# Two-layer compressed interaction network with embedding gathers and a top MLP

A Trainium2 kernel in raw Bass, and a series of changes to it. Each change is traced through the code, then its result is given.

The batch of 2048 rows runs as 8 iterations of 256 rows; each iteration has 8 chunks of 32 rows, and each chunk has 7 steps. GpSimd gathers the embedding rows, the vector engine splits them into high and low parts, and SP stores the parts to `e_scratch` and spreads them into the two `e_diag` buffers. The tensor engine replicates shifted fields into PSUM, the vector engine multiplies them, and three matmuls per step contract high and low parts into `x1_ps`. `make_g` then forms `G`, and one iteration later the tensor and scalar engines run the second layer and the MLP on it, ending in `y`, which SP stores. The five engine streams are written out by hand and are ordered only by counting semaphores, with ring slots, double buffers and two halves of `G`.

## The inputs

The reference program's inputs, by name, type and shape:

~~~text
dense_ctx: float32 [2048, 16]
ids: int32 [2048, 39]
tbl_0: float32 [1000, 16]
tbl_1: float32 [1000, 16]
tbl_2: float32 [125000, 16]
tbl_3: float32 [12500, 16]
tbl_4: float32 [12500, 16]
tbl_5: float32 [1000, 16]
tbl_6: float32 [125000, 16]
tbl_7: float32 [12500, 16]
tbl_8: float32 [125000, 16]
tbl_9: float32 [12500, 16]
tbl_10: float32 [1000, 16]
tbl_11: float32 [1250, 16]
tbl_12: float32 [125000, 16]
tbl_13: float32 [125000, 16]
tbl_14: float32 [1000, 16]
tbl_15: float32 [12500, 16]
tbl_16: float32 [125000, 16]
tbl_17: float32 [1000, 16]
tbl_18: float32 [1250, 16]
tbl_19: float32 [1250, 16]
tbl_20: float32 [125000, 16]
tbl_21: float32 [125000, 16]
tbl_22: float32 [12500, 16]
tbl_23: float32 [12500, 16]
tbl_24: float32 [1000, 16]
tbl_25: float32 [1000, 16]
tbl_26: float32 [125000, 16]
tbl_27: float32 [1250, 16]
tbl_28: float32 [125000, 16]
tbl_29: float32 [125000, 16]
tbl_30: float32 [12500, 16]
tbl_31: float32 [12500, 16]
tbl_32: float32 [1000, 16]
tbl_33: float32 [125000, 16]
tbl_34: float32 [1000, 16]
tbl_35: float32 [125000, 16]
tbl_36: float32 [12500, 16]
tbl_37: float32 [1000, 16]
tbl_38: float32 [12500, 16]
W_top1: float32 [272, 512]
b_top1: float32 [512]
W_top2: float32 [512, 256]
b_top2: float32 [256]
W_top3: float32 [256, 1]
L0_rec_W0: float32 [128, 1521]
L0_rec_W1: float32 [128, 4992]
~~~

## The kernel

This version passes the check below.

~~~python
import numpy as np
import concourse.bass as bass
from concourse import mybir
from contextlib import ExitStack
F = 39
D = 16
B = 2048
H = 128
SHIFTS = (F + 1) // 2
PER_TILE = 3
KT = -(-SHIFTS // PER_TILE)
ROWS = PER_TILE * F
TB = 128
TILES = B // TB
CB = 32
COLS = CB * D
CPT = TB // CB
TPI = 2
CPI = CPT * TPI
NB = TB * TPI
ITERS = B // NB
Q = COLS // 128
QB = CB // Q
FO = F + 1
ET = 4
DPB = D // ET
H1, H2 = 512, 256
M1, M2 = H1 // 128, H2 // 128
ET_STEPS = ((2, 3), (2, 4), (2, 5), (2, 6))
MLP1_STEPS = ((6, 0), (6, 1), (6, 2), (6, 4), (6, 5), (6, 6))
MLP2_STEPS = ((7, 1), (7, 2), (7, 3), (7, 4))
MLP3_STEP = (7, 6)
LO_RING = 2
RING = 4
REPS = KT + 1
REP_BANKS = 3
LAYER1 = ((0, 2, 1, 1, 1, 1, 1),) + 3 * ((2, 1, 1, 1, 1, 1, 1),) + ((2, 2, 1, 1, 1, 1, 0),)
def after(engine, semaphore, value):
    if isinstance(value, int) and value <= 0:
        return
    engine.wait_ge(semaphore, value)
def rows_of(k):
    return min(PER_TILE, SHIFTS - k * PER_TILE) * F
def fields_at(c, k):
    if not 1 <= c <= len(LAYER1):
        return range(0)
    first = sum(map(sum, LAYER1[:c - 1])) + sum(LAYER1[c - 1][:k])
    return range(first, first + LAYER1[c - 1][k])
def rep_bank(c, item):
    n = c * REPS + item
    return n % REP_BANKS if n + 1 < CPI * REPS else (n - 2) % REP_BANKS
def rep_before(c, item):
    bank, back = rep_bank(c, item), 0
    while True:
        item -= 1
        if item < 0:
            item, c, back = KT, (c - 1) % CPI, back + 1
        if rep_bank(c, item) == bank:
            return back, item
def chunk_after(it, c):
    return (it, c + 1) if c + 1 < CPI else (it + 1, 0)
def chunk_before(it, c):
    return (it, c - 1) if c else (it - 1, CPI - 1)
def cin_tower(nc, dense_t, ids, tables, w_top1, b_top1, w_top2, b_top2, w_top3, w0, w1,
              select, identity, e_scratch, out):
    f32, f32r, i32 = mybir.dt.float32, mybir.dt.float32r, mybir.dt.int32
    ALU = mybir.AluOpType
    ACT = mybir.ActivationFunctionType
    ctx = ExitStack()
    with ctx:
        def sb(name, shape, dt=f32):
            return ctx.enter_context(nc.sbuf_tensor(name, shape, dt))
        def ps(name, shape, dt=f32):
            return ctx.enter_context(nc.psum_tensor(name, shape, dt))
        def sem(name):
            return ctx.enter_context(nc.semaphore(name))
        SELECTED = ROWS + SHIFTS * F
        select_r = sb("select_r", [2 * FO, SELECTED], f32r)
        ident = sb("ident", [128, 128])
        w0_hi = sb("w0_hi", [ROWS, KT, H], f32r)
        w0_lo = sb("w0_lo", [ROWS, KT, H], f32r)
        w1T = sb("w1T", [H, F, H])
        wt1_cin = sb("wt1_cin", [128, 2, H1])
        wt1_dense = sb("wt1_dense", [D, H1])
        wt2 = sb("wt2", [128, M1, H2])
        wt3 = sb("wt3", [128, M2])
        bias1 = sb("bias1", [128, M1])
        bias2 = sb("bias2", [128, M2])
        ids_sb = [sb(f"ids_sb{n}", [128, F], i32) for n in range(2)]
        e_rows = [sb(f"e_rows{n}", [128, F * D]) for n in range(2)]
        e_parts = sb("e_parts", [128, D, 2, FO])
        eT = [sb(f"eT{n}", [2 * FO, TB, D], f32r) for n in range(2)]
        e3 = [sb(f"e3_{n}", [ROWS, COLS]) for n in range(2)]
        products = sb("products", [ROWS, RING, COLS])
        product_hi = sb("product_hi", [ROWS, RING, COLS], f32r)
        product_lo = sb("product_lo", [ROWS, LO_RING, COLS], f32r)
        x1 = sb("x1", [H, COLS])
        x1T_hi = sb("x1T_hi", [128, Q, H], f32r)
        x1T_lo = sb("x1T_lo", [128, Q, H], f32r)
        e_diag = [sb(f"e_diag{n}", [128, QB, Q, 2, FO], f32r) for n in range(2)]
        G = sb("G", [H, FO, 2 * NB])
        staging = G[:, :, :].rearrange("p f b -> p (f b)")
        w0_both = staging[0:ROWS, 0:2 * KT * H].rearrange("p (a k h) -> p a k h", a=2, k=KT)
        w0_sum = w0_both[:, 0, :, :]
        select_f = staging[0:2 * FO, 2 * KT * H:2 * KT * H + SELECTED]
        z2 = sb("z2", [H, NB])
        dense_now = sb("dense_now", [D, NB])
        h1 = sb("h1", [128, M1, NB])
        h2 = sb("h2", [128, M2, NB])
        y = sb("y", [1, NB])
        rep_ps = [ps(f"rep_ps{n}", [128, COLS]) for n in range(REP_BANKS)]
        x1_ps = ps("x1_ps", [H, COLS])
        aux_ps = ps("aux_ps", [128, 512])
        g_ps = [ps(f"g_ps{n}", [128, QB * FO]) for n in range(2)]
        mlp_ps = ps("mlp_ps", [128, 2, NB])
        consts_loaded = sem("consts_loaded")
        w0_loaded = sem("w0_loaded")
        w1_loaded = sem("w1_loaded")
        dense_loaded = sem("dense_loaded")
        mlp_loaded = sem("mlp_loaded")
        select_ready = sem("select_ready")
        w0_step = sem("w0_step")
        w0_split = sem("w0_split")
        ids_loaded = [sem(f"ids_loaded{n}") for n in range(2)]
        gathered = [sem(f"gathered{n}") for n in range(2)]
        tiles_begun = sem("tiles_begun")
        e_hi_ready = sem("e_hi_ready")
        split_done = sem("split_done")
        eT_in_ps = sem("eT_in_ps")
        eT_ready = sem("eT_ready")
        e3_in_ps = sem("e3_in_ps")
        e3_ready = sem("e3_ready")
        rep_in_ps = sem("rep_in_ps")
        product_ready = sem("product_ready")
        hi_ready = sem("hi_ready")
        lo_ready = sem("lo_ready")
        contracted = sem("contracted")
        x1_ready = sem("x1_ready")
        e_stored = sem("e_stored")
        e_diag_ready = [sem(f"e_diag_ready{n}") for n in range(2)]
        x1T_in_ps = sem("x1T_in_ps")
        x1T_hi_ready = sem("x1T_hi_ready")
        x1T_lo_ready = sem("x1T_lo_ready")
        g_in_ps = sem("g_in_ps")
        e_diag_free = sem("e_diag_free")
        g_ready = sem("g_ready")
        z2_in_ps = sem("z2_in_ps")
        z2_ready = sem("z2_ready")
        h1_in_ps = sem("h1_in_ps")
        h1_ready = sem("h1_ready")
        h2_in_ps = sem("h2_in_ps")
        h2_ready = sem("h2_ready")
        y_in_ps = sem("y_in_ps")
        y_ready = sem("y_ready")
        y_stored = sem("y_stored")
        block = ctx.enter_context(nc.Block())
        @block.sync
        def _(sp):
            for slot in range(TPI):
                sp.dma_start(ids_sb[slot][:, :], ids[slot * TB:(slot + 1) * TB, :]).then_inc(ids_loaded[slot], 16)
            sp.dma_start(ident[:, :], identity).then_inc(consts_loaded, 16)
            sp.dma_start(select_f, select).then_inc(consts_loaded, 16)
            sp.dma_start(w0_both, w0).then_inc(w0_loaded, 16)
            sp.dma_start(w1T[:, :, :], w1).then_inc(w1_loaded, 16)
            sp.dma_start(wt1_cin[:, :, :], w_top1[0:2 * H, :].rearrange("(k p) n -> p k n", p=128)).then_inc(mlp_loaded, 16)
            sp.dma_start(wt1_dense[:, :], w_top1[2 * H:2 * H + D, :]).then_inc(mlp_loaded, 16)
            sp.dma_start(wt2[:, :, :], w_top2.rearrange("(k p) n -> p k n", p=128)).then_inc(mlp_loaded, 16)
            sp.dma_start(wt3[:, :], w_top3).then_inc(mlp_loaded, 16)
            sp.dma_start(bias1[:, :], b_top1).then_inc(mlp_loaded, 16)
            sp.dma_start(bias2[:, :], b_top2).then_inc(mlp_loaded, 16)
            def store_parts(t, first_row):
                sp.wait_ge(split_done, t + 1)
                sp.dma_start(e_scratch[bass.ds(first_row, TB), :, :], e_parts[:, :, :, :].rearrange("b d q f -> b d (q f)")).then_inc(e_stored, 16)
            def spread(it, c):
                g = it * CPI + c
                if isinstance(it, int) and g == 0:
                    sp.wait_ge(e_stored, 16)
                sp.wait_ge(e_diag_free, g + 1)
                rows = e_scratch[bass.ds(it * NB + c * CB, CB), :, :].rearrange("(q b) d x -> b d q x", b=QB)
                for b in range(QB):
                    sp.dma_start(e_diag[c % 2][b * D:(b + 1) * D, b, :, :, :].rearrange("p q a f -> p q (a f)").bitcast(f32),
                                 rows[b]).then_inc(e_diag_ready[c % 2], 16)
            def load_dense(it):
                after(sp, h1_in_ps, 2 * it)
                sp.dma_start(dense_now[:, :], dense_t[:, bass.ds(it * NB, NB)]).then_inc(dense_loaded, 16)
            def store_y(it):
                sp.wait_ge(y_ready, it + 1)
                sp.dma_start(out.rearrange("b o -> o b")[:, bass.ds(it * NB, NB)], y[:, :]).then_inc(y_stored, 16)
            def body(it, first=False, final=False):
                for c in range(CPI):
                    spread(it, c)
                    if c % CPT == 1 and not (final and c >= CPT):
                        store_parts(it * TPI + c // CPT + 1, it * NB + (c // CPT + 1) * TB)
                    if c == 2 and not first:
                        load_dense(it - 1)
                    if c % CPT == 0 and not final:
                        slot = c // CPT
                        sp.wait_ge(gathered[slot], (it + 1) * (16 * F))
                        sp.dma_start(ids_sb[slot][:, :], ids[bass.ds((it + 1) * NB + slot * TB, TB), :]).then_inc(ids_loaded[slot], 16)
                if not first:
                    store_y(it - 1)
            store_parts(0, 0)
            body(0, first=True)
            with sp.Fori(1, ITERS - 1) as it:
                body(it)
            body(ITERS - 1, final=True)
            load_dense(ITERS - 1)
            store_y(ITERS - 1)
            sp.wait_ge(y_stored, 16 * ITERS)
        @block.gpsimd
        def _(pool):
            def body(it):
                for slot in range(TPI):
                    pool.wait_ge(ids_loaded[slot], it * 16 + 16)
                    after(pool, split_done, (it - 1) * TPI + slot + 1)
                    pool.sem_inc(tiles_begun, 1)
                    for f in range(F):
                        nc.gpsimd.indirect_dma_start(
                            out=e_rows[slot][:, f * D:(f + 1) * D], out_offset=None, in_=tables[f],
                            in_offset=bass.IndirectOffsetOnAxis(ap=ids_sb[slot][:, f:f + 1], axis=0),
                        ).then_inc(gathered[slot], 16)
            body(0)
            with pool.Fori(1, ITERS) as it:
                body(it)
        @block.tensor
        def _(pe):
            def columns(c):
                return eT[c // CPT][:, :, :].rearrange("r b d -> r (b d)")[:, c % CPT * COLS:(c % CPT + 1) * COLS]
            def transpose_e(t, n):
                pe.wait_ge(split_done, t + 1)
                after(pe, eT_ready, t * ET + n)
                for m in range(DPB):
                    last = nc.tensor.transpose(aux_ps[0:2 * FO, m * TB:(m + 1) * TB],
                                               e_parts[:, n * DPB + m, :, :].rearrange("b q f -> b (q f)"), ident[:, :])
                last.then_inc(eT_in_ps, 1)
            def replicate(it, c, item):
                g = it * CPI + c
                if item == 0 and c % CPT == 0:
                    pe.wait_ge(eT_ready, (it * TPI + c // CPT + 1) * ET)
                back, before = rep_before(c, item)
                if before == 0:
                    after(pe, e3_ready, g - back + 1)
                else:
                    after(pe, product_ready, (g - back) * KT + before)
                bank = rep_ps[rep_bank(c, item)]
                if item == 0:
                    nc.tensor.matmul(bank[0:ROWS, :], select_r[:, 0:ROWS], columns(c), start=True, stop=True).then_inc(e3_in_ps, 1)
                else:
                    rows, at = rows_of(item - 1), item * ROWS
                    nc.tensor.matmul(bank[0:rows, :], select_r[:, at:at + rows], columns(c), start=True, stop=True).then_inc(rep_in_ps, 1)
            def contract(it, c, k):
                g = it * CPI + c
                if k == 0:
                    after(pe, x1_ready, g)
                pe.wait_ge(hi_ready, g * KT + k + 1)
                rows, slot = rows_of(k), (c * KT + k) % RING
                nc.tensor.matmul(x1_ps[:, :], w0_hi[0:rows, k, :], product_hi[0:rows, slot, :], start=(k == 0), stop=False)
                nc.tensor.matmul(x1_ps[:, :], w0_lo[0:rows, k, :], product_hi[0:rows, slot, :], start=False, stop=False)
                pe.wait_ge(lo_ready, g * KT + k + 1)
                last = nc.tensor.matmul(x1_ps[:, :], w0_hi[0:rows, k, :], product_lo[0:rows, (c * KT + k) % LO_RING, :],
                                        start=False, stop=(k == KT - 1))
                last.then_inc(contracted, 1)
            def transpose_x1(it, c, final=False):
                g = it * CPI + c
                pe.wait_ge(x1_ready, g + 1)
                after(pe, x1T_lo_ready, g)
                if (c % CPT, 0) == (2, 0) and not final:
                    pe.wait_ge(eT_ready, (it * TPI + c // CPT + 2) * ET)
                for q in range(Q):
                    last = nc.tensor.transpose(aux_ps[:, q * 128:(q + 1) * 128], x1[:, q * 128:(q + 1) * 128], ident[:, :])
                last.then_inc(x1T_in_ps, 1)
            def make_g(it, c, q, final=False):
                g = it * CPI + c
                if q == 0:
                    pe.wait_ge(x1T_hi_ready, g + 1)
                    pe.wait_ge(x1T_lo_ready, g + 1)
                    pe.wait_ge(e_diag_ready[c % 2], (it * (CPI // 2) + c // 2 + 1) * (16 * QB))
                after(pe, g_ready, Q * g + q - 1)
                if q == Q - 1 and c % CPT == 2 and not final:
                    pe.wait_ge(e_stored, (it * TPI + c // CPT + 2) * 16)
                for n, (x, part) in enumerate(((x1T_hi, 0), (x1T_hi, 1), (x1T_lo, 0))):
                    last = nc.tensor.matmul(g_ps[q % 2][:, :], x[:, q, :], e_diag[c % 2][:, :, q, part, :],
                                            start=(n == 0), stop=(n == 2))
                last.then_inc(e_diag_free if q == Q - 1 else g_in_ps, 1)
            def layer1(it, fields):
                for j in fields:
                    if j == 0:
                        pe.wait_ge(g_ready, Q * CPI * (it + 1))
                        after(pe, y_ready, it)
                    last = nc.tensor.matmul(mlp_ps[:, 0, :], w1T[:, j, :], G[:, j, bass.ds(it % 2 * NB, NB)],
                                            start=(j == 0), stop=(j == F - 1))
                    if j == F - 1:
                        last.then_inc(z2_in_ps, 1)
            def mlp1(it, third):
                if third == 0:
                    pe.wait_ge(z2_ready, it + 1)
                    pe.wait_ge(dense_loaded, 16 * (it + 1))
                if third == 3:
                    pe.wait_ge(h1_ready, it * M1 + 2)
                operands = ((wt1_cin[:, 0, :], G[:, F, bass.ds(it % 2 * NB, NB)]), (wt1_dense[:, :], dense_now[:, :]),
                            (wt1_cin[:, 1, :], z2[:, :]))
                for n in (2 * third, 2 * third + 1):
                    m, part = n // 3, n % 3
                    weights, x = operands[part]
                    last = nc.tensor.matmul(mlp_ps[:, m % 2, :], weights[:, m * 128:(m + 1) * 128], x,
                                            start=(part == 0), stop=(part == 2))
                if third % 3 == 2:
                    last.then_inc(h1_in_ps, 1)
            def mlp2(it, quarter):
                if quarter == 0:
                    pe.wait_ge(h1_ready, (it + 1) * M1)
                for n in (2 * quarter, 2 * quarter + 1):
                    m, k = n // M1, n % M1
                    last = nc.tensor.matmul(mlp_ps[:, m, :], wt2[:, k, m * 128:(m + 1) * 128], h1[:, k, :],
                                            start=(k == 0), stop=(k == M1 - 1))
                if quarter == 3:
                    last.then_inc(h2_in_ps, 1)
            def mlp3(it):
                pe.wait_ge(h2_ready, (it + 1) * M2)
                for k in range(M2):
                    last = nc.tensor.matmul(mlp_ps[0:1, 0, :], wt3[:, k:k + 1], h2[:, k, :], start=(k == 0), stop=(k == M2 - 1))
                last.then_inc(y_in_ps, 1)
            def chunk(it, c, first=False, final=False):
                has_last = not (first and c == 0)
                has_next = not (final and c == CPI - 1)
                next_tile = it * TPI + c // CPT + 1
                makes_eT = not (final and c >= CPT)
                last = chunk_before(it, c)
                for k in range(KT):
                    for item in ((k + 5, k + 6) if k == KT - 1 else (k + 5,)):
                        if item < REPS:
                            replicate(it, c, item)
                        elif has_next:
                            replicate(*chunk_after(it, c), item - REPS)
                    if makes_eT and (c % CPT, k) in ET_STEPS:
                        if (c % CPT, k) == ET_STEPS[0]:
                            after(pe, x1T_lo_ready, it * CPI + c)
                        transpose_e(next_tile, ET_STEPS.index((c % CPT, k)))
                    if has_last:
                        if k == 1:
                            transpose_x1(*last, final and c >= CPT)
                        if k >= KT - Q:
                            make_g(*last, k - (KT - Q), final and c >= CPT)
                    if not first:
                        layer1(it - 1, fields_at(c, k))
                        if (c, k) in MLP1_STEPS:
                            mlp1(it - 1, MLP1_STEPS.index((c, k)))
                        if (c, k) in MLP2_STEPS:
                            mlp2(it - 1, MLP2_STEPS.index((c, k)))
                        if (c, k) == MLP3_STEP:
                            mlp3(it - 1)
                    contract(it, c, k)
            pe.wait_ge(consts_loaded, 32)
            for n in range(ET):
                transpose_e(0, n)
            pe.wait_ge(select_ready, 1)
            pe.wait_ge(w0_split, 2)
            for item in range(5):
                replicate(0, 0, item)
            for c in range(CPI):
                chunk(0, c, first=True)
            pe.wait_ge(w1_loaded, 16)
            pe.wait_ge(mlp_loaded, 6 * 16)
            with pe.Fori(1, ITERS - 1) as it:
                for c in range(CPI):
                    chunk(it, c)
            end = ITERS - 1
            for c in range(CPI):
                chunk(end, c, final=True)
            transpose_x1(end, CPI - 1)
            for q in range(Q):
                make_g(end, CPI - 1, q)
            layer1(end, range(F))
            for n in range(len(MLP1_STEPS)):
                mlp1(end, n)
            for n in range(len(MLP2_STEPS)):
                mlp2(end, n)
            mlp3(end)
        @block.scalar
        def _(act):
            def copy_eT(slot, t, n):
                act.wait_ge(eT_in_ps, t * ET + n + 1)
                nc.scalar.copy(eT[slot][:, :, n * DPB:(n + 1) * DPB].rearrange("r b d -> r d b"),
                               aux_ps[0:2 * FO, :].rearrange("r (d b) -> r d b", b=TB)).then_inc(eT_ready, 1)
            def copy_e3(it, c):
                act.wait_ge(e3_in_ps, it * CPI + c + 1)
                nc.scalar.copy(e3[c % 2][:, :], rep_ps[rep_bank(c, 0)][0:ROWS, :]).then_inc(e3_ready, 1)
            def round_product(it, c, k):
                g = it * CPI + c
                act.wait_ge(product_ready, g * KT + k + 1)
                after(act, contracted, g * KT + k + 1 - RING)
                n, rows = c * KT + k, rows_of(k)
                nc.scalar.copy(product_hi[0:rows, n % RING, :], products[0:rows, n % RING, :]).then_inc(hi_ready, 1)
            def copy_x1(it, c):
                act.wait_ge(contracted, (it * CPI + c + 1) * KT)
                nc.scalar.copy(x1[:, :], x1_ps[:, :]).then_inc(x1_ready, 1)
            def round_x1T(it, c):
                act.wait_ge(x1T_in_ps, it * CPI + c + 1)
                nc.scalar.copy(x1T_hi[:, :, :].rearrange("p q i -> p (q i)"), aux_ps[:, :]).then_inc(x1T_hi_ready, 1)
            def copy_g(it, c, q):
                if q == Q - 1:
                    act.wait_ge(e_diag_free, it * CPI + c + 3)
                else:
                    act.wait_ge(g_in_ps, (it * CPI + c) * (Q - 1) + q + 1)
                nc.scalar.copy(G[:, :, bass.ds(it % 2 * NB + c * CB + q * QB, QB)].rearrange("i f b -> i b f"),
                               g_ps[q % 2][:, :].rearrange("i (b f) -> i b f", f=FO)).then_inc(g_ready, 1)
            def copy_z2(it):
                act.wait_ge(z2_in_ps, it + 1)
                nc.scalar.copy(z2[:, :], mlp_ps[:, 0, :]).then_inc(z2_ready, 1)
            def relu1(it, pair):
                act.wait_ge(h1_in_ps, it * 2 + pair + 1)
                for m in (2 * pair, 2 * pair + 1):
                    nc.scalar.activation(h1[:, m, :], mlp_ps[:, m % 2, :], ACT.Relu, bias=bias1[:, m:m + 1]).then_inc(h1_ready, 1)
            def relu2(it):
                act.wait_ge(h2_in_ps, it + 1)
                for m in range(M2):
                    nc.scalar.activation(h2[:, m, :], mlp_ps[:, m, :], ACT.Relu, bias=bias2[:, m:m + 1]).then_inc(h2_ready, 1)
            def copy_y(it):
                act.wait_ge(y_in_ps, it + 1)
                after(act, y_stored, 16 * it)
                nc.scalar.copy(y[:, :], mlp_ps[0:1, 0, :]).then_inc(y_ready, 1)
            def chunk(it, c, first=False, final=False):
                has_last = not (first and c == 0)
                has_next = not (final and c == CPI - 1)
                next_tile = it * TPI + c // CPT + 1
                makes_eT = not (final and c >= CPT)
                last = chunk_before(it, c)
                for k in range(KT):
                    if k + 1 < KT:
                        round_product(it, c, k + 1)
                    elif has_next:
                        round_product(*chunk_after(it, c), 0)
                    if k == 0 and has_last:
                        copy_x1(*last)
                    if k == KT - 4 and has_next:
                        copy_e3(*chunk_after(it, c))
                    c1, k1 = (c, k - 1) if k else (c - 1, KT - 1)
                    if makes_eT and (c % CPT, k) in ET_STEPS:
                        copy_eT((c // CPT + 1) % TPI, next_tile, ET_STEPS.index((c % CPT, k)))
                    if k > KT - Q and has_last:
                        copy_g(*last, k1 - (KT - Q))
                    if k == 0 and not (first and c <= 1):
                        copy_g(*chunk_before(*last), Q - 1)
                    if not first and c1 >= 0:
                        if len(fields_at(c1, k1)) and fields_at(c1, k1)[-1] == F - 1:
                            copy_z2(it - 1)
                        if (c1, k1) in MLP1_STEPS[2::3]:
                            relu1(it - 1, MLP1_STEPS[2::3].index((c1, k1)))
                        if (c1, k1) == MLP2_STEPS[-1]:
                            relu2(it - 1)
                    if k == 1 and has_last:
                        round_x1T(*last)
                    if (c, k) == MLP3_STEP and not first:
                        copy_y(it - 1)
            for n in range(ET):
                copy_eT(0, 0, n)
            act.wait_ge(mlp_loaded, 6 * 16)
            copy_e3(0, 0)
            round_product(0, 0, 0)
            for c in range(CPI):
                chunk(0, c, first=True)
            with act.Fori(1, ITERS - 1) as it:
                for c in range(CPI):
                    chunk(it, c)
            end = ITERS - 1
            for c in range(CPI):
                chunk(end, c, final=True)
            copy_x1(end, CPI - 1)
            copy_g(end, CPI - 2, Q - 1)
            round_x1T(end, CPI - 1)
            for q in range(Q):
                copy_g(end, CPI - 1, q)
            copy_z2(end)
            for pair in range(M1 // 2):
                relu1(end, pair)
            relu2(end)
            copy_y(end)
        @block.vector
        def _(dve):
            dve.wait_ge(consts_loaded, 32)
            nc.vector.tensor_copy(select_r[:, :], select_f).then_inc(select_ready, 1)
            for n in range(2):
                nc.vector.memset(e_diag[n][:, :, :, :, :].bitcast(f32), 0.0).then_inc(e_diag_free, 1)
            nc.vector.memset(e_parts[:, :, 0, F], 1.0)
            nc.vector.memset(e_parts[:, :, 1, F], 0.0)
            dve.wait_ge(w0_loaded, 16)
            nc.vector.memset(w0_both[0:F, 1, 0, :], 0.0).then_inc(w0_step, 1)
            dve.wait_ge(w0_step, 1)
            nc.vector.tensor_tensor(w0_sum, w0_sum, w0_both[:, 1, :, :], ALU.add).then_inc(w0_step, 1)
            dve.wait_ge(w0_step, 2)
            nc.vector.tensor_copy(w0_hi[:, :, :], w0_sum).then_inc(w0_split, 1)
            dve.wait_ge(w0_split, 1)
            nc.vector.tensor_tensor(w0_lo[:, :, :], w0_sum, w0_hi[:, :, :].bitcast(f32), ALU.subtract).then_inc(w0_split, 1)
            def split_hi(t, it, slot):
                dve.wait_ge(gathered[slot], (it + 1) * (16 * F))
                after(dve, eT_in_ps, ET * t)
                after(dve, e_stored, 16 * t)
                nc.vector.tensor_copy(e_parts[:, :, 0, 0:F].bitcast(f32r),
                                      e_rows[slot][:, :].rearrange("b (f d) -> b d f", d=D)).then_inc(e_hi_ready, 1)
            def split_lo(t, slot):
                dve.wait_ge(e_hi_ready, t + 1)
                nc.vector.tensor_tensor(e_parts[:, :, 1, 0:F], e_rows[slot][:, :].rearrange("b (f d) -> b d f", d=D),
                                        e_parts[:, :, 0, 0:F], ALU.subtract).then_inc(split_done, 1)
            def multiply(it, c, k):
                g = it * CPI + c
                n, rows = c * KT + k, rows_of(k)
                if k == 0:
                    dve.wait_ge(e3_ready, g + 1)
                dve.wait_ge(rep_in_ps, g * KT + k + 1)
                nc.vector.tensor_tensor(products[0:rows, n % RING, :], rep_ps[rep_bank(c, k + 1)][0:rows, :],
                                        e3[c % 2][0:rows, :], ALU.mult).then_inc(product_ready, 1)
            def lower_part(it, c, k):
                g = it * CPI + c
                n, rows = c * KT + k, rows_of(k)
                dve.wait_ge(hi_ready, g * KT + k + 1)
                after(dve, contracted, g * KT + k + 1 - LO_RING)
                nc.vector.tensor_tensor(product_lo[0:rows, n % LO_RING, :], products[0:rows, n % RING, :],
                                        product_hi[0:rows, n % RING, :].bitcast(f32), ALU.subtract).then_inc(lo_ready, 1)
            def lower_x1T(it, c):
                dve.wait_ge(x1T_hi_ready, it * CPI + c + 1)
                nc.vector.tensor_tensor(x1T_lo[:, :, :].rearrange("p q i -> p (q i)"), aux_ps[:, :],
                                        x1T_hi[:, :, :].rearrange("p q i -> p (q i)").bitcast(f32),
                                        ALU.subtract).then_inc(x1T_lo_ready, 1)
            def chunk(it, c, first=False, final=False):
                has_last = not (first and c == 0)
                has_next = not (final and c == CPI - 1)
                last = chunk_before(it, c)
                for k in range(KT):
                    if k + 1 < KT:
                        multiply(it, c, k + 1)
                    elif has_next:
                        multiply(*chunk_after(it, c), 0)
                    lower_part(it, c, k)
                    if k == 2 and has_last:
                        lower_x1T(*last)
                    if c == 1 and k == 4:
                        split_hi(it * TPI + 1, it, 1)
                    if c == 1 and k == 6:
                        split_lo(it * TPI + 1, 1)
                    if c == CPT + 1 and k == 4 and not final:
                        split_hi(it * TPI + 2, it + 1, 0)
                    if c == CPT + 1 and k == 6 and not final:
                        split_lo(it * TPI + 2, 0)
            split_hi(0, 0, 0)
            split_lo(0, 0)
            multiply(0, 0, 0)
            for c in range(CPI):
                chunk(0, c, first=True)
            with dve.Fori(1, ITERS - 1) as it:
                for c in range(CPI):
                    chunk(it, c)
            end = ITERS - 1
            for c in range(CPI):
                chunk(end, c, final=True)
            lower_x1T(end, CPI - 1)
_INS = ["dense_ctx", "ids"] + [f"tbl_{f}" for f in range(F)] + [
    "W_top1", "b_top1", "W_top2", "b_top2", "W_top3", "L0_rec_W0", "L0_rec_W1"]
def _constants():
    copies = np.zeros((2, FO, ROWS + SHIFTS * F), np.float32)
    for j in range(F):
        for s in range(PER_TILE):
            copies[:, j, s * F + j] = 1.0
        for s in range(SHIFTS):
            copies[:, (j + s) % F, ROWS + s * F + j] = 1.0
    return {"select": copies.reshape(2 * FO, -1), "identity": np.eye(128, dtype=np.float32)}
def kernel(**inputs):
    import concourse.bacc as _bacc
    from concourse.bass_utils import run_bass_kernel_spmd as _run
    nc = _bacc.Bacc("TRN2", target_bir_lowering=False, num_devices=1)
    arrays, aps = {}, {}
    given = {name: np.ascontiguousarray(inputs[name]) for name in _INS}
    given.update(_constants())
    w0 = given["L0_rec_W0"].reshape(H, F, F)
    j = np.tile(np.arange(F), KT * PER_TILE)
    k = (j + np.repeat(np.arange(KT * PER_TILE), F)) % F
    both = np.stack([w0[:, j, k], w0[:, k, j]])
    given["L0_rec_W0"] = np.ascontiguousarray(both.reshape(2, H, KT, ROWS).transpose(3, 0, 2, 1))
    given["L0_rec_W1"] = np.ascontiguousarray(given["L0_rec_W1"].reshape(H, H, F).transpose(1, 2, 0))
    given["dense_ctx"] = np.ascontiguousarray(given["dense_ctx"].T)
    for name in ("b_top1", "b_top2", "W_top3"):
        given[name] = np.ascontiguousarray(given[name].reshape(-1, 128).T)
    for name, a in given.items():
        arrays[f"in_{name}_dram"] = a
        aps[name] = nc.dram_tensor(f"in_{name}_dram", a.shape, mybir.dt.from_np(a.dtype), kind="ExternalInput").ap()
    out = nc.dram_tensor("out_0_dram", (B, 1), mybir.dt.float32, kind="ExternalOutput").ap()
    e_scratch = nc.dram_tensor("e_scratch", (B, D, 2 * FO), mybir.dt.float32, kind="Internal").ap()
    cin_tower(nc, aps["dense_ctx"], aps["ids"], [aps[f"tbl_{f}"] for f in range(F)], aps["W_top1"], aps["b_top1"],
              aps["W_top2"], aps["b_top2"], aps["W_top3"], aps["L0_rec_W0"], aps["L0_rec_W1"],
              aps["select"], aps["identity"], e_scratch, out)
    r = _run(nc, [arrays], core_ids=[0])
    return r.results[0]["out_0_dram"]
~~~

## The check

Each version is built for the chip and then run in the instruction-level simulator with its race detector on. The run must end, and the outputs must be finite and agree with the reference within bounds. A version can fail by a data race (a PSUM bank conflict among them), a semaphore race, a deadlock, NaN or inf, wrong values, a read of memory that it has not written, or a refusal by the build. The simulator fills memory that was never written with NaN and refuses most reads of bytes that still belong to an earlier tile.

## Change 1, to the kernel above

~~~diff
--- before.py
+++ after.py
@@ -32,8 +32,9 @@
 MLP3_STEP = (7, 6)
 LO_RING = 2
 RING = 4
-REPS = KT + 1
+REPS = KT
 REP_BANKS = 3
+AHEAD = 5
 LAYER1 = ((0, 2, 1, 1, 1, 1, 1),) + 3 * ((2, 1, 1, 1, 1, 1, 1),) + ((2, 2, 1, 1, 1, 1, 0),)
 def after(engine, semaphore, value):
     if isinstance(value, int) and value <= 0:
@@ -47,14 +48,13 @@
     first = sum(map(sum, LAYER1[:c - 1])) + sum(LAYER1[c - 1][:k])
     return range(first, first + LAYER1[c - 1][k])
 def rep_bank(c, item):
-    n = c * REPS + item
-    return n % REP_BANKS if n + 1 < CPI * REPS else (n - 2) % REP_BANKS
+    return (c * REPS + item) % REP_BANKS
 def rep_before(c, item):
     bank, back = rep_bank(c, item), 0
     while True:
         item -= 1
         if item < 0:
-            item, c, back = KT, (c - 1) % CPI, back + 1
+            item, c, back = REPS - 1, (c - 1) % CPI, back + 1
         if rep_bank(c, item) == bank:
             return back, item
 def chunk_after(it, c):
@@ -91,6 +91,7 @@
         e_parts = sb("e_parts", [128, D, 2, FO])
         eT = [sb(f"eT{n}", [2 * FO, TB, D], f32r) for n in range(2)]
         e3 = [sb(f"e3_{n}", [ROWS, COLS]) for n in range(2)]
+        shifted = [sb(f"shifted{n}", [rows_of(KT - 1), COLS]) for n in range(2)]
         products = sb("products", [ROWS, RING, COLS])
         product_hi = sb("product_hi", [ROWS, RING, COLS], f32r)
         product_lo = sb("product_lo", [ROWS, LO_RING, COLS], f32r)
@@ -103,11 +104,11 @@
         w0_both = staging[0:ROWS, 0:2 * KT * H].rearrange("p (a k h) -> p a k h", a=2, k=KT)
         w0_sum = w0_both[:, 0, :, :]
         select_f = staging[0:2 * FO, 2 * KT * H:2 * KT * H + SELECTED]
-        z2 = sb("z2", [H, NB])
         dense_now = sb("dense_now", [D, NB])
         h1 = sb("h1", [128, M1, NB])
         h2 = sb("h2", [128, M2, NB])
-        y = sb("y", [1, NB])
+        z2 = h2[:, 1, :]
+        y = h2[0:1, 1, :]
         rep_ps = [ps(f"rep_ps{n}", [128, COLS]) for n in range(REP_BANKS)]
         x1_ps = ps("x1_ps", [H, COLS])
         aux_ps = ps("aux_ps", [128, 512])
@@ -131,6 +132,7 @@
         e3_in_ps = sem("e3_in_ps")
         e3_ready = sem("e3_ready")
         rep_in_ps = sem("rep_in_ps")
+        shifted_ready = [sem(f"shifted_ready{n}") for n in range(2)]
         product_ready = sem("product_ready")
         hi_ready = sem("hi_ready")
         lo_ready = sem("lo_ready")
@@ -180,6 +182,11 @@
                 for b in range(QB):
                     sp.dma_start(e_diag[c % 2][b * D:(b + 1) * D, b, :, :, :].rearrange("p q a f -> p q (a f)").bitcast(f32),
                                  rows[b]).then_inc(e_diag_ready[c % 2], 16)
+            def shift_rows(it, c):
+                sp.wait_ge(e3_ready, it * CPI + c + 1)
+                for n in range(rows_of(KT - 1) // F):
+                    shift = (KT - 1) * PER_TILE + n
+                    sp.dma_start(shifted[c % 2][n * F:(n + 1) * F, :], e3[c % 2][shift:shift + F, :]).then_inc(shifted_ready[c % 2], 16)
             def load_dense(it):
                 after(sp, h1_in_ps, 2 * it)
                 sp.dma_start(dense_now[:, :], dense_t[:, bass.ds(it * NB, NB)]).then_inc(dense_loaded, 16)
@@ -188,6 +195,7 @@
                 sp.dma_start(out.rearrange("b o -> o b")[:, bass.ds(it * NB, NB)], y[:, :]).then_inc(y_stored, 16)
             def body(it, first=False, final=False):
                 for c in range(CPI):
+                    shift_rows(it, c)
                     spread(it, c)
                     if c % CPT == 1 and not (final and c >= CPT):
                         store_parts(it * TPI + c // CPT + 1, it * NB + (c // CPT + 1) * TB)
@@ -327,11 +335,10 @@
                 makes_eT = not (final and c >= CPT)
                 last = chunk_before(it, c)
                 for k in range(KT):
-                    for item in ((k + 5, k + 6) if k == KT - 1 else (k + 5,)):
-                        if item < REPS:
-                            replicate(it, c, item)
-                        elif has_next:
-                            replicate(*chunk_after(it, c), item - REPS)
+                    if k + AHEAD < REPS:
+                        replicate(it, c, k + AHEAD)
+                    elif has_next:
+                        replicate(*chunk_after(it, c), k + AHEAD - REPS)
                     if makes_eT and (c % CPT, k) in ET_STEPS:
                         if (c % CPT, k) == ET_STEPS[0]:
                             after(pe, x1T_lo_ready, it * CPI + c)
@@ -355,7 +362,7 @@
                 transpose_e(0, n)
             pe.wait_ge(select_ready, 1)
             pe.wait_ge(w0_split, 2)
-            for item in range(5):
+            for item in range(AHEAD):
                 replicate(0, 0, item)
             for c in range(CPI):
                 chunk(0, c, first=True)
@@ -432,7 +439,7 @@
                         round_product(*chunk_after(it, c), 0)
                     if k == 0 and has_last:
                         copy_x1(*last)
-                    if k == KT - 4 and has_next:
+                    if k == REPS - AHEAD and has_next:
                         copy_e3(*chunk_after(it, c))
                     c1, k1 = (c, k - 1) if k else (c - 1, KT - 1)
                     if makes_eT and (c % CPT, k) in ET_STEPS:
@@ -506,8 +513,13 @@
                 n, rows = c * KT + k, rows_of(k)
                 if k == 0:
                     dve.wait_ge(e3_ready, g + 1)
-                dve.wait_ge(rep_in_ps, g * KT + k + 1)
-                nc.vector.tensor_tensor(products[0:rows, n % RING, :], rep_ps[rep_bank(c, k + 1)][0:rows, :],
+                if k < KT - 1:
+                    dve.wait_ge(rep_in_ps, g * (KT - 1) + k + 1)
+                    x = rep_ps[rep_bank(c, k + 1)]
+                else:
+                    dve.wait_ge(shifted_ready[c % 2], (it * (CPI // 2) + c // 2 + 1) * (16 * rows // F))
+                    x = shifted[c % 2]
+                nc.vector.tensor_tensor(products[0:rows, n % RING, :], x[0:rows, :],
                                         e3[c % 2][0:rows, :], ALU.mult).then_inc(product_ready, 1)
             def lower_part(it, c, k):
                 g = it * CPI + c
~~~

The change drops the last replicate of each chunk, has SP copy those rows from e3 into shifted by DMA, and places z2 and y inside h2[:, 1, :]. Two things are to be checked: whether each shift_rows copy has finished reading e3 before copy_e3 refills that buffer, and whether store_y has finished reading y before the next iteration's copy_z2 writes the same bytes.

`copy_e3` for chunk c + 2 refills `e3[c % 2]` at k = 2 of the scalar engine's chunk c + 1. At k = 5 of chunk c that stream ran `round_product(it, c, 6)`, which waits for `multiply(it, c, 6)`. The multiply waits for 16 * 78 // 39 = 32 more on `shifted_ready[c % 2]`, the full sum of both copies, and the next pair on that semaphore needs the refill's `e3_ready` first. The copies have read `e3` before the refill.

`z2` and `y` share `h2[:, 1, :]`. SP issues `store_y(6)` last in `body(ITERS - 1, final=True)`; its completion takes `y_stored` from 96 to 112. The scalar engine's last `y_stored` wait before `copy_z2(7)` is in `copy_y(6)`, for 16 * 6 = 96, covering stores 0 to 5.

`copy_z2(7)` waits only on `z2_in_ps`. Behind it stand `g_ready`, fed by spreads issued before that store, and `y_ready`, which starts the store. The Trainium skill's page "DMA: Bandwidth & Descriptors" makes the full increment the proof that a DMA has finished. `copy_z2(7)` may overwrite `y` during the read.

Verdict: it fails with a data race.

Result: the version failed with a data race.

~~~text
RaceCondition: Single-core race (core 0)
WRITE(h2) without proper synchronization with prior op READ(h2) that updates y_stored to 112, but this WRITE only waited on y_stored >= 96. The prior op is SDMA packets on HWDGE queue of SP (qSPDynamicHW) engines 0 (#695 on engine 0).
Prior Instruction I-713 :  SP DMACopy wait:S[y_ready]>=7 out=[dt.float32@out_0_dram_set+1536:[[256, 1], [1, 256]]] in=[dt.float32@h2_set+256:[[512, 1], [1, 256]]] queue=qSPDynamicHW mode=Copy oob_is_err=True cce_op=AluOpType.bypass single_packet=False ant_dge_precooked=True  update:S[y_stored]+=16
Current Instruction I-5376 : ACT TensorCopy wait:S[z2_in_ps]>=8 out=[dt.float32@h2_set+256:[[512, 128], [1, 256]]] in=[dt.float32@mlp_ps_set:[[512, 128], [1, 256]]]  update:S[z2_ready]++1
~~~

## Change 2, to the kernel above

~~~diff
--- before.py
+++ after.py
@@ -137,7 +137,7 @@
         contracted = sem("contracted")
         x1_ready = sem("x1_ready")
         e_stored = sem("e_stored")
-        e_diag_ready = [sem(f"e_diag_ready{n}") for n in range(2)]
+        e_diag_ready = sem("e_diag_ready")
         x1T_in_ps = sem("x1T_in_ps")
         x1T_hi_ready = sem("x1T_hi_ready")
         x1T_lo_ready = sem("x1T_lo_ready")
@@ -179,7 +179,7 @@
                 rows = e_scratch[bass.ds(it * NB + c * CB, CB), :, :].rearrange("(q b) d x -> b d q x", b=QB)
                 for b in range(QB):
                     sp.dma_start(e_diag[c % 2][b * D:(b + 1) * D, b, :, :, :].rearrange("p q a f -> p q (a f)").bitcast(f32),
-                                 rows[b]).then_inc(e_diag_ready[c % 2], 16)
+                                 rows[b]).then_inc(e_diag_ready, 16)
             def load_dense(it):
                 after(sp, h1_in_ps, 2 * it)
                 sp.dma_start(dense_now[:, :], dense_t[:, bass.ds(it * NB, NB)]).then_inc(dense_loaded, 16)
@@ -274,7 +274,7 @@
                 if q == 0:
                     pe.wait_ge(x1T_hi_ready, g + 1)
                     pe.wait_ge(x1T_lo_ready, g + 1)
-                    pe.wait_ge(e_diag_ready[c % 2], (it * (CPI // 2) + c // 2 + 1) * (16 * QB))
+                    pe.wait_ge(e_diag_ready, (g + 1) * (16 * QB))
                 after(pe, g_ready, Q * g + q - 1)
                 if q == Q - 1 and c % CPT == 2 and not final:
                     pe.wait_ge(e_stored, (it * TPI + c // CPT + 2) * 16)
~~~

The change replaces the two alternating e_diag_ready semaphores with one that counts the spread DMAs of all chunks. Two things are to be checked: whether e_diag_ready can reach (g + 1) * (16 * QB) only after every DMA of chunk g has landed, and whether the e_diag_free wait in spread keeps each e_diag buffer from being refilled before make_g has read it.

`QB` is 8, so each `spread` adds 8 * 16 = 128 to `e_diag_ready`, and `make_g` for chunk 0 waits for 128. `spread(0, 0)` needs `e_diag_free` at 1 and `spread(0, 1)` needs it at 2. The two memsets supply both counts before any `make_g` runs, and between the two spreads SP waits only on `gathered[0]`. Sixteen DMAs, worth 256, can therefore be in flight when the tensor engine reaches its wait.

The Trainium skill's page "DMA: Bandwidth & Descriptors" says that a DMA's engines post their increments independently, and that a later DMA's increments can fill an earlier one's count. With 127 from chunk 0 and 1 from chunk 1 the wait passes while part of chunk 0 is missing, and the matmuls read the memset's zeros in `e_diag[0]`.

From g = 2 on, `spread` waits for g + 1, which is the two memsets plus g - 1 finished chunks, 0 to g - 2. Chunk g - 2 was the last reader of that buffer and matmuls complete in order, so no refill comes early. That same lead of two chunks lets both chunks count on one semaphore.

Verdict: it fails with a semaphore race.

Result: the version failed with a semaphore race.

~~~text
SemaphoreRace: PE (I-1265) waits for semaphore $126 e_diag_ready >= 128, which can be met by SP (I-68) (incremented it to 16), SP (I-69) (incremented it to 32), SP (I-70) (incremented it to 48), SP (I-71) (incremented it to 64), SP (I-72) (incremented it to 80), SP (I-73) (incremented it to 96), SP (I-74) (incremented it to 112), SP (I-75) (incremented it to 128) and also by SP (I-79) (incremented it to 144), SP (I-80) (incremented it to 160), SP (I-81) (incremented it to 176), SP (I-82) (incremented it to 192), SP (I-83) (incremented it to 208), SP (I-84) (incremented it to 224), SP (I-85) (incremented it to 240), SP (I-86) (incremented it to 256): on hardware the wait may pass after either.
~~~

## Change 3, to the kernel above

~~~diff
--- before.py
+++ after.py
@@ -32,8 +32,9 @@
 MLP3_STEP = (7, 6)
 LO_RING = 2
 RING = 4
-REPS = KT + 1
+REPS = KT
 REP_BANKS = 3
+AHEAD = 5
 LAYER1 = ((0, 2, 1, 1, 1, 1, 1),) + 3 * ((2, 1, 1, 1, 1, 1, 1),) + ((2, 2, 1, 1, 1, 1, 0),)
 def after(engine, semaphore, value):
     if isinstance(value, int) and value <= 0:
@@ -47,14 +48,13 @@
     first = sum(map(sum, LAYER1[:c - 1])) + sum(LAYER1[c - 1][:k])
     return range(first, first + LAYER1[c - 1][k])
 def rep_bank(c, item):
-    n = c * REPS + item
-    return n % REP_BANKS if n + 1 < CPI * REPS else (n - 2) % REP_BANKS
+    return (c * REPS + item) % REP_BANKS
 def rep_before(c, item):
     bank, back = rep_bank(c, item), 0
     while True:
         item -= 1
         if item < 0:
-            item, c, back = KT, (c - 1) % CPI, back + 1
+            item, c, back = REPS - 1, (c - 1) % CPI, back + 1
         if rep_bank(c, item) == bank:
             return back, item
 def chunk_after(it, c):
@@ -91,6 +91,7 @@
         e_parts = sb("e_parts", [128, D, 2, FO])
         eT = [sb(f"eT{n}", [2 * FO, TB, D], f32r) for n in range(2)]
         e3 = [sb(f"e3_{n}", [ROWS, COLS]) for n in range(2)]
+        shifted = [sb(f"shifted{n}", [rows_of(KT - 1), COLS]) for n in range(2)]
         products = sb("products", [ROWS, RING, COLS])
         product_hi = sb("product_hi", [ROWS, RING, COLS], f32r)
         product_lo = sb("product_lo", [ROWS, LO_RING, COLS], f32r)
@@ -103,11 +104,11 @@
         w0_both = staging[0:ROWS, 0:2 * KT * H].rearrange("p (a k h) -> p a k h", a=2, k=KT)
         w0_sum = w0_both[:, 0, :, :]
         select_f = staging[0:2 * FO, 2 * KT * H:2 * KT * H + SELECTED]
-        z2 = sb("z2", [H, NB])
         dense_now = sb("dense_now", [D, NB])
         h1 = sb("h1", [128, M1, NB])
         h2 = sb("h2", [128, M2, NB])
-        y = sb("y", [1, NB])
+        z2 = h2[:, 1, :]
+        y = h2[0:1, 1, :]
         rep_ps = [ps(f"rep_ps{n}", [128, COLS]) for n in range(REP_BANKS)]
         x1_ps = ps("x1_ps", [H, COLS])
         aux_ps = ps("aux_ps", [128, 512])
@@ -131,6 +132,7 @@
         e3_in_ps = sem("e3_in_ps")
         e3_ready = sem("e3_ready")
         rep_in_ps = sem("rep_in_ps")
+        shifted_ready = [sem(f"shifted_ready{n}") for n in range(2)]
         product_ready = sem("product_ready")
         hi_ready = sem("hi_ready")
         lo_ready = sem("lo_ready")
@@ -180,6 +182,11 @@
                 for b in range(QB):
                     sp.dma_start(e_diag[c % 2][b * D:(b + 1) * D, b, :, :, :].rearrange("p q a f -> p q (a f)").bitcast(f32),
                                  rows[b]).then_inc(e_diag_ready[c % 2], 16)
+            def shift_rows(it, c):
+                sp.wait_ge(e3_ready, it * CPI + c + 1)
+                for n in range(rows_of(KT - 1) // F):
+                    shift = (KT - 1) * PER_TILE + n
+                    sp.dma_start(shifted[c % 2][n * F:(n + 1) * F, :], e3[c % 2][shift:shift + F, :]).then_inc(shifted_ready[c % 2], 16)
             def load_dense(it):
                 after(sp, h1_in_ps, 2 * it)
                 sp.dma_start(dense_now[:, :], dense_t[:, bass.ds(it * NB, NB)]).then_inc(dense_loaded, 16)
@@ -188,6 +195,7 @@
                 sp.dma_start(out.rearrange("b o -> o b")[:, bass.ds(it * NB, NB)], y[:, :]).then_inc(y_stored, 16)
             def body(it, first=False, final=False):
                 for c in range(CPI):
+                    shift_rows(it, c)
                     spread(it, c)
                     if c % CPT == 1 and not (final and c >= CPT):
                         store_parts(it * TPI + c // CPT + 1, it * NB + (c // CPT + 1) * TB)
@@ -327,11 +335,10 @@
                 makes_eT = not (final and c >= CPT)
                 last = chunk_before(it, c)
                 for k in range(KT):
-                    for item in ((k + 5, k + 6) if k == KT - 1 else (k + 5,)):
-                        if item < REPS:
-                            replicate(it, c, item)
-                        elif has_next:
-                            replicate(*chunk_after(it, c), item - REPS)
+                    if k + AHEAD < REPS:
+                        replicate(it, c, k + AHEAD)
+                    elif has_next:
+                        replicate(*chunk_after(it, c), k + AHEAD - REPS)
                     if makes_eT and (c % CPT, k) in ET_STEPS:
                         if (c % CPT, k) == ET_STEPS[0]:
                             after(pe, x1T_lo_ready, it * CPI + c)
@@ -355,7 +362,7 @@
                 transpose_e(0, n)
             pe.wait_ge(select_ready, 1)
             pe.wait_ge(w0_split, 2)
-            for item in range(5):
+            for item in range(AHEAD):
                 replicate(0, 0, item)
             for c in range(CPI):
                 chunk(0, c, first=True)
@@ -417,7 +424,6 @@
                     nc.scalar.activation(h2[:, m, :], mlp_ps[:, m, :], ACT.Relu, bias=bias2[:, m:m + 1]).then_inc(h2_ready, 1)
             def copy_y(it):
                 act.wait_ge(y_in_ps, it + 1)
-                after(act, y_stored, 16 * it)
                 nc.scalar.copy(y[:, :], mlp_ps[0:1, 0, :]).then_inc(y_ready, 1)
             def chunk(it, c, first=False, final=False):
                 has_last = not (first and c == 0)
@@ -432,7 +438,7 @@
                         round_product(*chunk_after(it, c), 0)
                     if k == 0 and has_last:
                         copy_x1(*last)
-                    if k == KT - 4 and has_next:
+                    if k == REPS - AHEAD and has_next:
                         copy_e3(*chunk_after(it, c))
                     c1, k1 = (c, k - 1) if k else (c - 1, KT - 1)
                     if makes_eT and (c % CPT, k) in ET_STEPS:
@@ -506,8 +512,13 @@
                 n, rows = c * KT + k, rows_of(k)
                 if k == 0:
                     dve.wait_ge(e3_ready, g + 1)
-                dve.wait_ge(rep_in_ps, g * KT + k + 1)
-                nc.vector.tensor_tensor(products[0:rows, n % RING, :], rep_ps[rep_bank(c, k + 1)][0:rows, :],
+                if k < KT - 1:
+                    dve.wait_ge(rep_in_ps, g * (KT - 1) + k + 1)
+                    x = rep_ps[rep_bank(c, k + 1)]
+                else:
+                    dve.wait_ge(shifted_ready[c % 2], (it * (CPI // 2) + c // 2 + 1) * (16 * rows // F))
+                    x = shifted[c % 2]
+                nc.vector.tensor_tensor(products[0:rows, n % RING, :], x[0:rows, :],
                                         e3[c % 2][0:rows, :], ALU.mult).then_inc(product_ready, 1)
             def lower_part(it, c, k):
                 g = it * CPI + c
~~~

The change produces each chunk's last shifted operand by DMA into shifted, makes z2 and y views of h2[:, 1, :], and removes the y_stored wait from copy_y. Two things are to be checked: whether every write to h2[:, 1, :] comes after the previous store_y has finished reading y, and whether the shifted_ready count in multiply covers both DMAs of its chunk.

In each iteration the scalar engine writes `h2[:, 1, :]` three times: in `copy_z2`, in `relu2` with m = 1, and in `copy_y`. With the line gone from `copy_y`, its stream holds no wait on `y_stored`; the one remaining stands at the end of SP's code. SP issues `store_y(6)` last in `body(ITERS - 1, final=True)`, once `copy_y(6)` has raised `y_ready` to 7. `copy_z2(7)` then needs only `z2_in_ps` at 8. The tensor engine reaches that through `g_ready`, whose spreads SP issued before this store, and through `y_ready`, which marks the store's start and not its end.

So `copy_z2(7)` can write partition 0 of those bytes while the DMA still reads `y` for iteration 6. `relu2(7)` and `copy_y(7)` have no `y_stored` wait either, but `copy_z2(7)` stands first in the stream and is met first.

For k = 6, `rows` is 78, so `multiply` waits for 16 * 78 // 39 = 32 per chunk of that parity. `shift_rows` issues two DMAs of 16, and the next pair needs a later `e3_ready`. That count covers both copies.

Verdict: it fails with a data race.

Result: the version failed with a data race.

~~~text
RaceCondition: Single-core race (core 0)
WRITE(h2) without proper synchronization with prior op READ(h2) that updates y_stored to 112, but this WRITE only waited on y_stored >= 0. The prior op is SDMA packets on HWDGE queue of SP (qSPDynamicHW) engines 0 (#695 on engine 0).
Prior Instruction I-713 :  SP DMACopy wait:S[y_ready]>=7 out=[dt.float32@out_0_dram_set+1536:[[256, 1], [1, 256]]] in=[dt.float32@h2_set+256:[[512, 1], [1, 256]]] queue=qSPDynamicHW mode=Copy oob_is_err=True cce_op=AluOpType.bypass single_packet=False ant_dge_precooked=True  update:S[y_stored]+=16
Current Instruction I-5372 : ACT TensorCopy wait:S[z2_in_ps]>=8 out=[dt.float32@h2_set+256:[[512, 128], [1, 256]]] in=[dt.float32@mlp_ps_set:[[512, 128], [1, 256]]]  update:S[z2_ready]++1
~~~

## Change 4, to the kernel above

~~~diff
--- before.py
+++ after.py
@@ -32,8 +32,9 @@
 MLP3_STEP = (7, 6)
 LO_RING = 2
 RING = 4
-REPS = KT + 1
+REPS = KT
 REP_BANKS = 3
+AHEAD = 5
 LAYER1 = ((0, 2, 1, 1, 1, 1, 1),) + 3 * ((2, 1, 1, 1, 1, 1, 1),) + ((2, 2, 1, 1, 1, 1, 0),)
 def after(engine, semaphore, value):
     if isinstance(value, int) and value <= 0:
@@ -47,14 +48,13 @@
     first = sum(map(sum, LAYER1[:c - 1])) + sum(LAYER1[c - 1][:k])
     return range(first, first + LAYER1[c - 1][k])
 def rep_bank(c, item):
-    n = c * REPS + item
-    return n % REP_BANKS if n + 1 < CPI * REPS else (n - 2) % REP_BANKS
+    return (c * REPS + item) % REP_BANKS
 def rep_before(c, item):
     bank, back = rep_bank(c, item), 0
     while True:
         item -= 1
         if item < 0:
-            item, c, back = KT, (c - 1) % CPI, back + 1
+            item, c, back = REPS - 1, (c - 1) % CPI, back + 1
         if rep_bank(c, item) == bank:
             return back, item
 def chunk_after(it, c):
@@ -91,6 +91,7 @@
         e_parts = sb("e_parts", [128, D, 2, FO])
         eT = [sb(f"eT{n}", [2 * FO, TB, D], f32r) for n in range(2)]
         e3 = [sb(f"e3_{n}", [ROWS, COLS]) for n in range(2)]
+        shifted = [sb(f"shifted{n}", [rows_of(KT - 1), COLS]) for n in range(2)]
         products = sb("products", [ROWS, RING, COLS])
         product_hi = sb("product_hi", [ROWS, RING, COLS], f32r)
         product_lo = sb("product_lo", [ROWS, LO_RING, COLS], f32r)
@@ -103,11 +104,11 @@
         w0_both = staging[0:ROWS, 0:2 * KT * H].rearrange("p (a k h) -> p a k h", a=2, k=KT)
         w0_sum = w0_both[:, 0, :, :]
         select_f = staging[0:2 * FO, 2 * KT * H:2 * KT * H + SELECTED]
-        z2 = sb("z2", [H, NB])
         dense_now = sb("dense_now", [D, NB])
         h1 = sb("h1", [128, M1, NB])
         h2 = sb("h2", [128, M2, NB])
-        y = sb("y", [1, NB])
+        z2 = h2[:, 1, :]
+        y = h2[0:1, 1, :]
         rep_ps = [ps(f"rep_ps{n}", [128, COLS]) for n in range(REP_BANKS)]
         x1_ps = ps("x1_ps", [H, COLS])
         aux_ps = ps("aux_ps", [128, 512])
@@ -131,6 +132,7 @@
         e3_in_ps = sem("e3_in_ps")
         e3_ready = sem("e3_ready")
         rep_in_ps = sem("rep_in_ps")
+        shifted_ready = [sem(f"shifted_ready{n}") for n in range(2)]
         product_ready = sem("product_ready")
         hi_ready = sem("hi_ready")
         lo_ready = sem("lo_ready")
@@ -180,6 +182,11 @@
                 for b in range(QB):
                     sp.dma_start(e_diag[c % 2][b * D:(b + 1) * D, b, :, :, :].rearrange("p q a f -> p q (a f)").bitcast(f32),
                                  rows[b]).then_inc(e_diag_ready[c % 2], 16)
+            def shift_rows(it, c):
+                sp.wait_ge(e3_ready, it * CPI + c + 1)
+                for n in range(rows_of(KT - 1) // F):
+                    shift = (KT - 1) * PER_TILE + n
+                    sp.dma_start(shifted[c % 2][n * F:(n + 1) * F, :], e3[c % 2][shift:shift + F, :]).then_inc(shifted_ready[c % 2], 16)
             def load_dense(it):
                 after(sp, h1_in_ps, 2 * it)
                 sp.dma_start(dense_now[:, :], dense_t[:, bass.ds(it * NB, NB)]).then_inc(dense_loaded, 16)
@@ -188,6 +195,7 @@
                 sp.dma_start(out.rearrange("b o -> o b")[:, bass.ds(it * NB, NB)], y[:, :]).then_inc(y_stored, 16)
             def body(it, first=False, final=False):
                 for c in range(CPI):
+                    shift_rows(it, c)
                     spread(it, c)
                     if c % CPT == 1 and not (final and c >= CPT):
                         store_parts(it * TPI + c // CPT + 1, it * NB + (c // CPT + 1) * TB)
@@ -327,11 +335,10 @@
                 makes_eT = not (final and c >= CPT)
                 last = chunk_before(it, c)
                 for k in range(KT):
-                    for item in ((k + 5, k + 6) if k == KT - 1 else (k + 5,)):
-                        if item < REPS:
-                            replicate(it, c, item)
-                        elif has_next:
-                            replicate(*chunk_after(it, c), item - REPS)
+                    if k + AHEAD < REPS:
+                        replicate(it, c, k + AHEAD)
+                    elif has_next:
+                        replicate(*chunk_after(it, c), k + AHEAD - REPS)
                     if makes_eT and (c % CPT, k) in ET_STEPS:
                         if (c % CPT, k) == ET_STEPS[0]:
                             after(pe, x1T_lo_ready, it * CPI + c)
@@ -355,7 +362,7 @@
                 transpose_e(0, n)
             pe.wait_ge(select_ready, 1)
             pe.wait_ge(w0_split, 2)
-            for item in range(5):
+            for item in range(AHEAD):
                 replicate(0, 0, item)
             for c in range(CPI):
                 chunk(0, c, first=True)
@@ -405,6 +412,7 @@
                 nc.scalar.copy(G[:, :, bass.ds(it % 2 * NB + c * CB + q * QB, QB)].rearrange("i f b -> i b f"),
                                g_ps[q % 2][:, :].rearrange("i (b f) -> i b f", f=FO)).then_inc(g_ready, 1)
             def copy_z2(it):
+                after(act, y_stored, 16 * it)
                 act.wait_ge(z2_in_ps, it + 1)
                 nc.scalar.copy(z2[:, :], mlp_ps[:, 0, :]).then_inc(z2_ready, 1)
             def relu1(it, pair):
@@ -432,7 +440,7 @@
                         round_product(*chunk_after(it, c), 0)
                     if k == 0 and has_last:
                         copy_x1(*last)
-                    if k == KT - 4 and has_next:
+                    if k == REPS - AHEAD and has_next:
                         copy_e3(*chunk_after(it, c))
                     c1, k1 = (c, k - 1) if k else (c - 1, KT - 1)
                     if makes_eT and (c % CPT, k) in ET_STEPS:
@@ -506,8 +514,13 @@
                 n, rows = c * KT + k, rows_of(k)
                 if k == 0:
                     dve.wait_ge(e3_ready, g + 1)
-                dve.wait_ge(rep_in_ps, g * KT + k + 1)
-                nc.vector.tensor_tensor(products[0:rows, n % RING, :], rep_ps[rep_bank(c, k + 1)][0:rows, :],
+                if k < KT - 1:
+                    dve.wait_ge(rep_in_ps, g * (KT - 1) + k + 1)
+                    x = rep_ps[rep_bank(c, k + 1)]
+                else:
+                    dve.wait_ge(shifted_ready[c % 2], (it * (CPI // 2) + c // 2 + 1) * (16 * rows // F))
+                    x = shifted[c % 2]
+                nc.vector.tensor_tensor(products[0:rows, n % RING, :], x[0:rows, :],
                                         e3[c % 2][0:rows, :], ALU.mult).then_inc(product_ready, 1)
             def lower_part(it, c, k):
                 g = it * CPI + c
~~~

The change produces each chunk's last shifted operand by DMA into shifted, makes z2 and y views of h2[:, 1, :], and adds a y_stored wait to copy_z2. Two things are to be checked: whether that wait orders every later write to h2[:, 1, :] after the previous store_y, and whether SP reaches each shift_rows and store_y without a cycle of waits.

The scalar engine writes `h2[:, 1, :]` in the order `copy_z2(it)`, `relu2(it)`, `copy_y(it)`. The first opens with `after(act, y_stored, 16 * it)`. `store_y(it)` needs `y_ready` at it + 1, which `copy_y(it)` raises, so only stores 0 to it - 1 can have been issued, and 16 * it is their whole sum. By the Trainium skill's page "DMA: Bandwidth & Descriptors" the full count means that they have finished. All three writes stand behind it; for it = 0 there is no earlier store. Within an iteration `relu2(it)` waits for `h2_in_ps`, after `mlp1` has read `z2`, and `copy_y(it)` waits for `y_in_ps`, after `mlp3` has read `h2`.

`shift_rows(it, c)` waits for `copy_e3`, called at k = 2 of the chunk before, and stands behind the `spread` of chunk g - 1, which needs `make_g` of chunk g - 3, issued in tensor chunk g - 2. `store_parts` waits for `split_lo` in chunk 1 or 5, whose multiplies use shifts already issued.

`store_y(it - 1)` ends SP's body and waits for `copy_y(it - 1)` at chunk 7, k = 6. `copy_z2(it)` asks for it at chunk 5, k = 6 of the next iteration, or after the last chunk. Each wait points to earlier work, so no circle closes.

Verdict: it passes the check.

Result: the version passed the check.

## Change 5, on top of change 4

~~~diff
--- before.py
+++ after.py
@@ -425,7 +425,6 @@
                     nc.scalar.activation(h2[:, m, :], mlp_ps[:, m, :], ACT.Relu, bias=bias2[:, m:m + 1]).then_inc(h2_ready, 1)
             def copy_y(it):
                 act.wait_ge(y_in_ps, it + 1)
-                after(act, y_stored, 16 * it)
                 nc.scalar.copy(y[:, :], mlp_ps[0:1, 0, :]).then_inc(y_ready, 1)
             def chunk(it, c, first=False, final=False):
                 has_last = not (first and c == 0)
~~~

The change removes the y_stored wait from copy_y and leaves the one in copy_z2 as the only wait on that semaphore in the scalar engine's code. Two things are to be checked: whether copy_z2 waits for the same y_stored count ahead of copy_y in every iteration, and whether no store_y can begin reading y between that wait and copy_y's write.

In a loop trip the scalar engine calls `copy_z2(it - 1)` at chunk 5, k = 6, where the step before handled field 38, and `copy_y(it - 1)` at chunk 7, k = 6. After the last chunk it calls `copy_z2(end)`, `relu1`, `relu2` and `copy_y(end)`. `copy_z2` holds `after(act, y_stored, 16 * it)` with the same argument that `copy_y` had, and `y_stored` only gains 16 per store. For argument 0 the required count is 0 and no store precedes. The same count is therefore met earlier in the same in-order stream in every iteration.

`store_y(it)` begins with `sp.wait_ge(y_ready, it + 1)`. `y_ready` rises by one per `copy_y`, on that copy's completion, so it + 1 is reached only when `copy_y(it)` has written `y`. The stores that can exist before then are 0 to it - 1, and 16 * it is their full sum, which `copy_z2(it)` has already seen.

Between that wait and the write in `copy_y(it)`, every issued store has finished and the next one is still held by `y_ready`. No DMA reads `h2[0:1, 1, :]` in that interval.

Verdict: it passes the check.

Result: the version passed the check.
